# A change to a kernel

A Trainium2 kernel in raw Bass. Each change is traced through the code before it is run; then its result is given, and at the end why.

## The inputs

The reference program's inputs, by name, type and shape:

~~~text
x: float32 [8, 256, 128]
ctx_768: float32 [8, 256, 96]
L0_xattn_W_Q: float32 [128, 128]
L0_xattn_W_K: float32 [96, 128]
L0_xattn_W_V: float32 [96, 128]
L0_xattn_W_O: float32 [128, 128]
L0_xattn_ln_lat_g: float32 [128]
L0_xattn_ln_lat_b: float32 [128]
L0_xattn_ln_in_g: float32 [96]
L0_xattn_ln_in_b: float32 [96]
L0_ffn_W_r: float32 [128, 128]
L0_ffn_W_k: float32 [128, 128]
L0_ffn_W_v: float32 [128, 128]
L0_ffn_mu_r: float32 [128]
L0_ffn_mu_k: float32 [128]
L1_xattn_Wq: float32 [128, 128]
L1_xattn_bq: float32 [128]
L1_xattn_Wk: float32 [96, 128]
L1_xattn_bk: float32 [128]
L1_xattn_Wv: float32 [96, 128]
L1_xattn_bv: float32 [128]
L1_xattn_W1: float32 [128, 256]
L1_xattn_b1: float32 [256]
L1_xattn_W2: float32 [256, 128]
L1_xattn_b2: float32 [128]
L1_ffn_router_w: float32 [8, 128]
L1_ffn_w_gate: float32 [8, 256, 128]
L1_ffn_w_up: float32 [8, 256, 128]
L1_ffn_w_down: float32 [8, 128, 256]
L2_xattn_Wq: float32 [128, 128]
L2_xattn_bq: float32 [128]
L2_xattn_Wk: float32 [96, 128]
L2_xattn_bk: float32 [128]
L2_xattn_Wv: float32 [96, 128]
L2_xattn_bv: float32 [128]
L2_xattn_Wo: float32 [128, 128]
L2_xattn_bo: float32 [128]
L2_ffn_ln_g: float32 [128]
L2_ffn_ln_b: float32 [128]
L2_ffn_rW: float32 [128, 8]
L2_ffn_rb: float32 [8]
L2_ffn_W1: float32 [8, 128, 256]
L2_ffn_b1: float32 [8, 256]
L2_ffn_W2: float32 [8, 256, 128]
L2_ffn_b2: float32 [8, 128]
L3_xattn_ln1_g: float32 [128]
L3_xattn_ln1_b: float32 [128]
L3_xattn_ln2_g: float32 [96]
L3_xattn_ln2_b: float32 [96]
L3_xattn_Wq: float32 [128, 128]
L3_xattn_bq: float32 [128]
L3_xattn_Wk: float32 [96, 128]
L3_xattn_bk: float32 [128]
L3_xattn_Wv: float32 [96, 128]
L3_xattn_bv: float32 [128]
L3_xattn_Wo: float32 [128, 128]
L3_xattn_bo: float32 [128]
L3_ffn_gate_w: float32 [8, 128]
L3_ffn_w1: float32 [8, 128, 128]
L3_ffn_w2: float32 [8, 128, 128]
L3_ffn_w3: float32 [8, 128, 128]
L3_ffn_w1s: float32 [1, 128, 128]
L3_ffn_w2s: float32 [1, 128, 128]
L3_ffn_w3s: float32 [1, 128, 128]
~~~

## The kernel

This version passes the check below. Parts that the changes do not touch are left out, as marked.

~~~python
from contextlib import ExitStack
import concourse.bass as bass
from concourse import mybir
import numpy as np
F32 = mybir.dt.float32
BF16 = mybir.dt.bfloat16
F16 = mybir.dt.float16
ALU = mybir.AluOpType
ACT = mybir.ActivationFunctionType
AX = mybir.AxisListType.X
P = 128
B = 8
T = 256
D = 128
C = 96
NT = B * T // P
EPS = 1e-5
NBLK = 4
BLK = B * T // NBLK
BT = BLK // P
E = 8
# ... lines 22 to 28 left out
PACKS = {
# ... lines 30 to 41 left out
STAGES = [s for s in PACKS if s != "consts"]
ATT = ("att0", "att1", "att2")
MOE = ("moe1", "moe2", "moe3")
# ... lines 45 to 49 left out
H = HEADS
# ... lines 51 to 65 stand in the diff
    "qk_ready": ALL_ATT,
# ... lines 67 to 98 left out
    "rden_ready": {"att3": (1, 8)},
# ... lines 100 to 114 stand in the diff
    "y_psum": {"moe1": (8, 4), "moe2": (8, 4), "moe3": (9, 4)},
# ... lines 116 to 126 left out
    def done(self, name, stage, b, k=None):
# ... lines 128 to 138 left out
def build(nc, args, out):
    counts = Counts()
    done = counts.done
    with ExitStack() as ctx:
        def sb(name, shape, dt=F32):
            return ctx.enter_context(nc.sbuf_tensor(name, shape, dt))
        sem = {name: ctx.enter_context(nc.semaphore(name)) for name in EVENTS}
        loaded = {name: ctx.enter_context(nc.semaphore(f"loaded_{name}")) for name in (*PACKS, "x", "ctx", "ctxt")}
# ... lines 147 to 151 left out
        wt_out = ctx.enter_context(nc.semaphore("wt_out"))
        scale_in = [ctx.enter_context(nc.semaphore(f"scale_in{i}")) for i in range(2)]
        stored = ctx.enter_context(nc.semaphore("stored"))
        x_sb = sb("x_sb", [P, NT, D])
# ... lines 156 to 162 left out
        def par(stage, name, rows=P):
            at = 0
            for n, w in PACKS[stage]:
                if n == name:
                    return pack[stage][0:rows, at:at + w]
                at += w
            raise KeyError(name)
        ident = par("consts", "ident")
        ident16 = sb("ident16", [P, P], BF16)
        index8 = par("consts", "index")
        stats = sb("stats", [P, NT, 6])
        moments = sb("moments", [P, NT, 2])
        var_eps = sb("var_eps", [P, 2, NT])
        rstd = sb("rstd", [P, 2, NT])
        neghalf = sb("neghalf", [P, 2, NT])
        z = sb("z", [P, NT, D])
        zt = sb("zt", [P, B, 1 + T])
# ... lines 180 to 200 left out
        lg = sb("lg", [P, NT, E])
        rt = [sb(f"rt{i}", [P, NT, E]) for i in range(3)]
        rs = [sb(f"rs{i}", [P, NT]) for i in range(4)]
        weights = sb("weights", [P, NT, E])
        wt = sb("wt", [E, B * T])
# ... lines 206 to 217 left out
        scratch = nc.dram_tensor("weights_t", (E, B * T), F32, kind="Internal").ap()
        ps = ctx.enter_context(nc.psum_tensor("ps", [P, 8, 512], F32))
        TURN, SIDE = 4, 7
# ... lines 221 to 238 left out
        def wait_sums(eng, s, a, u):
# ... lines 240 to 245 stand in the diff
            value = done(name, stage, b, k)
            if isinstance(value, int) and value <= 0:
                return
# ... lines 249 to 254 stand in the diff
                eng.wait_ge(sem["x_updated"], done("x_updated", prev, 99))
# ... lines 256 to 271 left out
        def _(sp):
# ... lines 273 to 281 left out
            for s in ATT:
                nh, dh = H[s], D // H[s]
                if s == "att2":
                    sp.wait_ge(sem["x_updated"], done("x_updated", "moe1", 99))
                    sp.dma_start(pack["moe2"][:, 0:cols["moe2"]], args["moe2"]).then_inc(loaded["moe2"], 16)
                for step in range(B + 1):
# ... lines 288 to 302 left out
                    if valid(m):
                        wait(sp, "maxt_ready", s, m)
                        wait(sp, "cols_psum", s, m - 3)
                        sp.dma_start(stack[m % 3][MAXROW:MAXROW + 3, 0:nh, 0, :], maxt[0:3 * nh, :])\
# ... lines 307 to 320 stand in the diff
                        wait(sp, "zs_ready", "moe3", (n - 2) // E, (n - 2) % E)
                    src = scratch[e:e + 1, blk * BLK:(blk + 1) * BLK].broadcast_to([P, BLK])
                    sp.dma_start(scale_sb[:, n % 2, :], src).then_inc(scale_in[n % 2], 16)
# ... lines 324 to 328 left out
        def _(dve):
# ... lines 330 to 346 left out
                last.then_inc(sem["stats_taken"], 1)
# ... lines 348 to 350 left out
                last.then_inc(sem["moments_ready"], 1)
            def apply_norm(s, n, context):
# ... lines 353 to 360 left out
                if context:
                    for t in range(2):
                        cn = ctx_sb[:, 2 * n + t, :]
# ... lines 364 to 400 stand in the diff
                    wait(dve, "cols_psum", prev, 99)
# ... lines 402 to 446 left out
                        .then_inc(sem["x_updated"], 1)
# ... lines 448 to 450 left out
                for step in range(B + 3):
                    p, m, a, d, n = step, step - 1, step - 2, step - 3, step + 1
                    for u in range(nh):
# ... lines 454 to 462 left out
                                                  AX, ALU.max, negate=True).then_inc(sem["max_done"], 1)
# ... lines 464 to 495 left out
                        if valid(d) and u == (10 if s == "att1" else 6):
# ... lines 497 to 506 stand in the diff
                        this, prev = zt[:, 2 * a:2 * a + 2, 1:1 + T], zt[:, 2 * a:2 * a + 2, 0:T]
                        wait(dve, "zt_ready", s, 0, a)
                        wait(dve, "mix_ready", s, a - 1)
                        dve.tensor_tensor(mixd[:, :, :], this, prev, ALU.subtract).then_inc(sem["diff_ready"], 1)
# ... lines 511 to 517 left out
                    if m >= 0:
# ... lines 519 to 523 left out
                        dve.tensor_tensor(xm, xm, gv[:, :].rearrange("p (t c) -> p t c", t=BT), ALU.add)\
                            .then_inc(sem["x_updated"], 1)
# ... lines 526 to 532 stand in the diff
                        wait(dve, "s_psum", s, m)
# ... lines 534 to 539 stand in the diff
                        bv = par(s, "bv").unsqueeze(1).to_broadcast([P, 2, D])
                        dve.tensor_tensor(v2[:, p % 3, :, :], ps[:, 1, 0:2 * D].rearrange("p (t c) -> p t c", t=2), bv,
                                          ALU.add).then_inc(sem["v_ready"], 1)
# ... lines 543 to 550 left out
                    if valid(m):
                        wait(dve, "p_ready", s, m)
                        dve.reciprocal(rden3[:, m % 2, :], den3[:, m % 2, :]).then_inc(sem["rden_ready"], 1)
                    if valid(d):
                        wait(dve, "proj_psum", s, d)
# ... lines 556 to 609 stand in the diff
                dve.tensor_tensor(ht[:, i % 2, 0, :], ps[:, 2 * (i % 2) + 1, :], gated[:, i % 2, :], ALU.mult)\
# ... lines 611 to 619 left out
                last.then_inc(sem["x_updated"], 1)
            def block_of(s, blk, first):
                for e in range(E):
                    if s == "moe1":
                        for c in range(2):
                            wait(dve, "gate_done", s, blk, 2 * e + c)
# ... lines 626 to 641 stand in the diff
                            if i >= 1:
                                mul_h(s, blk, i - 1)
                            if i < E:
                                n = blk * E + i
                                dve.wait_ge(scale_in[n % 2], 16 * (n // 2 + 1))
                                wait(dve, "up_psum", s, blk, i - 1) if i >= 2 else \
                                    wait(dve, "up_psum", s, blk - 1, E - 1 + i)
                                dve.tensor_tensor(zs[:, i % 2, :].rearrange("p (b t) -> p b t", b=2),
# ... lines 650 to 668 stand in the diff
                add_y(s, NBLK - 1, E - 1)
# ... lines 670 to 678 left out
# ... lines 679 to 704 stand in the diff
                wait(pool, "x_updated", s, d - 1)
                bo = par(s, "bo").unsqueeze(1).to_broadcast([P, 2, D])
                pool.tensor_tensor(xb[:, :, :], x_sb[:, 2 * d:2 * d + 2, :], bo, ALU.add).then_inc(sem["xb_ready"], 1)
# ... lines 708 to 713 left out
            for s in STAGES:
                pool.wait_ge(loaded[s], 16)
                if s in ATT:
# ... lines 717 to 725 left out
                    for step in range(B + 3):
                        p, m, a, d, n = step, step - 1, step - 2, step - 3, step + 1
                        for u in range(nh):
# ... lines 729 to 736 left out
                            if u == 2 and valid(p):
                                wait(pool, "qk1_ready", s, p)
# ... lines 739 to 744 stand in the diff
                                wait(pool, "v0_ready", s, p)
                                pool.tensor_tensor(v_rest[:, :, :].rearrange(by_head, h=nh),
                                                   v[:, :, :].rearrange(by_head, h=nh), parts_view(p % 3, s, 0),
                                                   ALU.subtract).then_inc(sem["vrest_ready"], 1)
# ... lines 749 to 754 left out
                if s == "ffn0":
# ... lines 756 to 760 left out
                    for i in range(3):
# ... lines 762 to 768 stand in the diff
                        wait(pool, "proj_psum", s, a - 1)
# ... lines 770 to 775 stand in the diff
            act.wait_ge(const_ready, 1)
            def copy_turned(s, p):
                wait(act, "zt_psum", s, p)
                wait(act, "qk_psum", s, p - 1)
                dst = zt[:, 0, 1:1 + T]
                if s == "att0":
                    wait(act, "v_psum", s, p - 1)
                    nc.scalar.activation(dst, ps[:, TURN, 0:T], ACT.Identity, bias=par(s, "xb"), scale=par(s, "xg"))
                    last = nc.scalar.activation(ct[:, 0, :], ps[0:C, TURN, T:2 * T], ACT.Identity, bias=par(s, "cb", C),
                                                scale=par(s, "cg", C))
# ... lines 786 to 795 stand in the diff
                        last = nc.scalar.activation(dst, src, ACT.Copy)
                    last.then_inc(sem["zt_ready"], 1)
            def attention(s):
# ... lines 799 to 801 left out
                for step in range(B + 3):
# ... lines 803 to 832 left out
                    if valid(m):
# ... lines 834 to 836 left out
                        nc.scalar.activation(maxt[0:3 * nh, :], ps[0:3 * nh, SIDE, 0:T // 2].bitcast(BF16), ACT.Copy)\
# ... lines 838 to 843 stand in the diff
                for a in range(NBLK):
# ... lines 845 to 849 left out
            def single_head():
# ... lines 851 to 853 left out
                for step in range(B + 2):
# ... lines 855 to 861 left out
                                .then_inc(sem["zt_ready"], 1)
# ... lines 863 to 882 left out
                    if valid(d):
# ... lines 884 to 890 stand in the diff
                        wait(act, "up_psum", s, blk, k)
                        if s == "moe1":
                            wait(act, "h_ready", s, blk, k - 2)
                            nc.scalar.activation(gated[:, c, :], ps[:, 2 * c, :], ACT.Silu).then_inc(sem["gate_done"], 1)
                        else:
# ... lines 896 to 909 stand in the diff
                            wait(act, "up_psum", s, blk, i)
# ... lines 911 to 918 stand in the diff
                act.wait_ge(loaded[s], 16)
# ... lines 920 to 928 left out
        def _(pe):
            pe.wait_ge(const_ready, 1)
            def turn(s, p):
                wait(pe, "z_ready", s, p)
                for t in range(2):
                    last = pe.transpose(ps[:, TURN, t * P:(t + 1) * P], z[:, t, :], ident)
                if s == "att0":
# ... lines 936 to 947 stand in the diff
                    last = pe.transpose(ps[:, bank, t * P:(t + 1) * P], o[:, t, :], ident)
                last.then_inc(sem["ot_psum"], 1)
# ... lines 950 to 955 left out
            def attention(s):
# ... lines 957 to 996 left out
                for step in range(B + 3):
# ... lines 998 to 1006 left out
                                .then_inc(sem["qk_psum"], 1)
# ... lines 1008 to 1049 left out
                    if valid(n):
                        wait(pe, "qk_ready", s, p)
                        wait(pe, "hid_ready", s, d) if s == "att1" else wait(pe, "x_updated", s, d)
                        turn(s, n)
# ... lines 1054 to 1059 stand in the diff
                for a in range(NBLK):
# ... lines 1061 to 1073 left out
            def single_head():
# ... lines 1075 to 1080 left out
                    last.then_inc(sem["zt_psum"], 1)
                turn_context(0)
                for step in range(B + 2):
# ... lines 1084 to 1089 left out
                            .then_inc(sem["qk_psum"], 1)
# ... lines 1091 to 1122 left out
                    if valid(d):
                        wait(pe, "ot_ready", s, d - 1)
# ... lines 1125 to 1132 stand in the diff
                        k = 2 * e + c
# ... lines 1134 to 1137 left out
            def block_of(s, blk, first):
                for e in range(E):
                    for c in range(2):
# ... lines 1141 to 1149 stand in the diff
                                             zt[:, bass.ds(2 * blk, 2), 1:1 + T], start=True, stop=True)
                        last.then_inc(sem["up_psum"], 1)
                    if e >= 1:
# ... lines 1153 to 1177 stand in the diff
                                rhs = zs[:, (i - 1) % 2, :] if i else zt[:, 2 * blk:2 * blk + 2, 1:1 + T]
# ... lines 1179 to 1182 left out
                            if i >= 1:
                                q = i - 1
# ... lines 1185 to 1190 stand in the diff
                                                     ht[:, q % 2, 0, t * P:(t + 1) * P],
# ... lines 1192 to 1211 stand in the diff
                    attention(s)
# ... lines 1213 to 1234 left out
        one.update(bq=col(bq), bk=col(bk), bv=row(f[name + "bv"]))
# ... lines 1236 to 1263 left out
    both = {w: np.concatenate([f[n + w], f[n + w + "s"]]).transpose(1, 0, 2).reshape(P, -1) for w in ("w1", "w2", "w3")}
# ... lines 1265 to 1268 left out
        at = 0
# ... lines 1270 to 1289 left out
~~~

## The check

Each version is built for the chip and then run in the instruction-level simulator with its race detector on. The run must end, and the outputs must be finite and agree with the reference within bounds. A version can fail by a data race, a semaphore race, a deadlock, NaN or inf, wrong values, a read of memory that it has not written, or a refusal by the build. The simulator fills memory that was never written with NaN and refuses most reads of bytes that still belong to an earlier tile.

## Change 1, to the kernel above

~~~diff
--- before.py
+++ after.py
@@ -51,15 +51,18 @@
 PER_BATCH = {s: (1, 8) for s in ATT}
 ALL_ATT = {s: (1, 8) for s in (*ATT, "att3")}
 AT_ONCE = ("ffn0", "moe1", "moe2", "att3", "moe3")
+GROUPS = (range(0, NT - BT), range(NT - BT, NT))
+ROUTE_STEPS = {"moe1": 20, "moe2": 21, "moe3": 17}
+NORM_GROUPS = {s: (2 if s in MOE else 1, 1) for s in AT_ONCE}
 EVENTS = {
-    "stats_taken": {**PER_BATCH, **{s: (1, 1) for s in AT_ONCE}},
-    "moments_ready": {**PER_BATCH, **{s: (1, 1) for s in AT_ONCE}},
-    "var_ready": {**PER_BATCH, **{s: (1, 1) for s in AT_ONCE}},
-    "rstd_ready": {**PER_BATCH, **{s: (1, 1) for s in AT_ONCE}},
+    "stats_taken": {**PER_BATCH, **NORM_GROUPS},
+    "moments_ready": {**PER_BATCH, **NORM_GROUPS},
+    "var_ready": {**PER_BATCH, **NORM_GROUPS},
+    "rstd_ready": {**PER_BATCH, **NORM_GROUPS},
     "z_ready": {**PER_BATCH, **{s: (4, 1) for s in AT_ONCE}},
     "zt_psum": {**PER_BATCH, **{s: (4, 1) for s in AT_ONCE}, "att3": (8, 1)},
     "zt_ready": {**PER_BATCH, **{s: (4, 1) for s in AT_ONCE}, "att3": (8, 1)},
-    "x_plus": {"moe2": (1, 1)},
+    "x_plus": {"moe2": (2, 1)},
     "x_updated": {**{s: (1, 8) for s in STAGES}, "ffn0": (1, 4), "moe1": (8, 4), "moe2": (8, 4), "moe3": (1, 4)},
     "qk_psum": ALL_ATT,
     "v_psum": ALL_ATT,
@@ -100,15 +103,15 @@
     "pt_psum": {"att3": (1, 8)},
     "pt_ready": {"att3": (1, 8)},
     "pv_psum": {"att3": (1, 8)},
-    "logits_psum": {s: (1, 1) for s in MOE},
-    "route_steps": {"moe1": (20, 1), "moe2": (21, 1), "moe3": (17, 1)},
-    "route_exp_in": {s: (1, 1) for s in MOE},
-    "route_exp": {s: (1, 1) for s in MOE},
-    "weights_ready": {s: (1, 1) for s in MOE},
-    "wt_psum": {s: (1, 1) for s in ("moe2", "moe3")},
-    "wt_ready": {s: (1, 1) for s in ("moe2", "moe3")},
-    "bias_psum": {"moe2": (1, 1)},
-    "bias_added": {"moe2": (1, 1)},
+    "logits_psum": {s: (2, 1) for s in MOE},
+    "route_steps": {s: (2 * n, 1) for s, n in ROUTE_STEPS.items()},
+    "route_exp_in": {s: (2, 1) for s in MOE},
+    "route_exp": {s: (2, 1) for s in MOE},
+    "weights_ready": {s: (2, 1) for s in MOE},
+    "wt_psum": {s: (4, 1) for s in ("moe2", "moe3")},
+    "wt_ready": {s: (4, 1) for s in ("moe2", "moe3")},
+    "bias_psum": {"moe2": (4, 1)},
+    "bias_added": {"moe2": (4, 1)},
     "up_psum": {"moe1": (16, 4), "moe2": (16, 4), "moe3": (9, 4)},
     "gate_done": {"moe1": (16, 4), "moe3": (9, 4)},
     "h_ready": {"moe1": (16, 4), "moe2": (16, 4), "moe3": (9, 4)},
@@ -240,6 +243,12 @@
             g = a * H[s] + u - RING
             if g >= 0:
                 wait(eng, "sums_done", s, g // H[s], g % H[s])
+        def logits_at(tiles):
+            return ps[:, 1 if tiles[0] in GROUPS[0] else SIDE, tiles[0] * E:(tiles[-1] + 1) * E]
+        def turn_bank(s, i):
+            return (0, 1, 0, 6)[i] if s in MOE else i
+        def wt_bank(s, i):
+            return (2, 3, SIDE, SIDE)[i] if s == "moe3" else SIDE
         def valid(b):
             return 0 <= b < B
         def wait(eng, name, stage, b, k=None):
@@ -249,6 +258,8 @@
             eng.wait_ge(sem[name], value)
         def before(stage):
             return STAGES[STAGES.index(stage) - 1] if STAGES.index(stage) else None
+        def after(stage):
+            return STAGES[STAGES.index(stage) + 1]
         def wait_x(eng, stage):
             prev = before(stage)
             if prev:
@@ -307,14 +318,21 @@
                             .then_inc(maxrow_in[m % 3], 16)
             sp.wait_ge(sem["x_updated"], done("x_updated", "moe2", 99))
             sp.dma_start(pack["moe3"][:, 0:cols["moe3"]], args["moe3"]).then_inc(loaded["moe3"], 16)
-            wait(sp, "wt_ready", "moe3", 0)
-            sp.dma_start(scratch, wt[:, :]).then_inc(wt_out, 16)
+            def spread(first, last):
+                at = slice(first * BLK, (last + 1) * BLK)
+                wait(sp, "wt_ready", "moe3", 0, last)
+                sp.dma_start(scratch[:, at], wt[:, at]).then_inc(wt_out, 16)
+            spread(0, NBLK - 2)
             sp.wait_ge(wt_out, 16)
             def store(blk):
                 wait(sp, "x_updated", "moe3", blk)
                 sp.dma_start(out.rearrange("(n p) d -> p n d", p=P)[:, blk * BT:(blk + 1) * BT, :],
                              x_sb[:, blk * BT:(blk + 1) * BT, :]).then_inc(stored, 16)
             for blk in range(NBLK):
+                if blk == 1:
+                    spread(NBLK - 1, NBLK - 1)
+                if blk == NBLK - 1:
+                    sp.wait_ge(wt_out, 32)
                 for e in range(E):
                     n = blk * E + e
                     if n >= 2:
@@ -364,37 +382,43 @@
                         last = dve.tensor_scalar(cn, cn, moments[:, 2 + t, 0:1], rstd[:, 0, 2 + t:3 + t],
                                                  ALU.subtract, ALU.mult)
                 last.then_inc(sem["z_ready"], 1)
-            def norm_all(s):
-                wait_x(dve, s)
+            def stats_all(s, g=0, tiles=range(NT)):
+                if tiles[-1] == NT - 1:
+                    wait_x(dve, s)
+                else:
+                    wait(dve, "x_updated", before(s), tiles[-1] // 2)
                 wait(dve, "rstd_ready", before(s), 99)
-                for t in range(NT):
+                for t in tiles:
                     last = dve.bn_stats(stats[:, t, :], x_sb[:, t, :])
                 last.then_inc(sem["stats_taken"], 1)
-                wait(dve, "stats_taken", s, 0)
-                for t in range(NT):
+                wait(dve, "stats_taken", s, 0, g)
+                for t in tiles:
                     last = dve.bn_aggr(moments[:, t, :], stats[:, t, :])
                 last.then_inc(sem["moments_ready"], 1)
-                wait(dve, "moments_ready", s, 0)
-                wait(dve, "rstd_ready", s, 0)
+            def apply_all(s, g=0, tiles=range(NT)):
+                wait(dve, "moments_ready", s, 0, g)
+                wait(dve, "rstd_ready", s, 0, g)
                 wait(dve, "zt_psum", before(s), 99)
-                for t in range(NT):
+                for t in tiles:
                     last = dve.tensor_scalar(z[:, t, :], x_sb[:, t, :], moments[:, t, 0:1], rstd[:, 0, t:t + 1],
                                              ALU.subtract, ALU.mult)
                     if t % 4 == 3:
                         last.then_inc(sem["z_ready"], 1)
-            def plus_norm(s):
-                wait(dve, "zt_psum", s, 0)
-                for t in range(NT):
+            def plus_norm(s, g):
+                tiles = GROUPS[g]
+                wait(dve, "zt_psum", s, 0, tiles[-1] // BT)
+                for t in tiles:
                     last = dve.tensor_scalar(z[:, t, :], x_sb[:, t, :], moments[:, t, 0:1], rstd[:, 1, t:t + 1],
                                              ALU.subtract, ALU.mult)
                 last.then_inc(sem["x_plus"], 1)
-                wait(dve, "x_plus", s, 0)
-                for t in range(0, NT, 4):
-                    last = dve.tensor_tensor(x_sb[:, t:t + 4, :], x_sb[:, t:t + 4, :], z[:, t:t + 4, :], ALU.add)
+                wait(dve, "x_plus", s, 0, g)
+                for t in range(tiles[0], tiles[-1], BT):
+                    last = dve.tensor_tensor(x_sb[:, t:t + BT, :], x_sb[:, t:t + BT, :], z[:, t:t + BT, :], ALU.add)
             def attention(s):
                 nh, dh = H[s], D // H[s]
                 context = s == "att0"
                 bias = s != "att0"
+                nxt = after(s)
                 dve.wait_ge(loaded[s], 16)
                 if s != "att0":
                     prev = ATT[ATT.index(s) - 1]
@@ -497,10 +521,17 @@
                             residual(d)
                         if valid(n) and u == nh - 2:
                             apply_norm(s, n, context)
+                        if nxt in MOE and step == B + 1 and u == 1:
+                            stats_all(nxt, 0, GROUPS[0])
+                        if nxt in MOE and step == B + 1 and u == 4:
+                            apply_all(nxt, 0, GROUPS[0])
+                        if nxt in MOE and step == B + 2 and u == 1:
+                            route_logits(nxt, 0)
             def token_mix():
                 s = "ffn0"
                 dve.wait_ge(loaded[s], 16)
-                norm_all(s)
+                stats_all(s)
+                apply_all(s)
                 for step in range(NBLK + 1):
                     a, m = step, step - 1
                     if a < NBLK:
@@ -526,7 +557,8 @@
             def single_head():
                 s = "att3"
                 dve.wait_ge(loaded[s], 16)
-                norm_all(s)
+                stats_all(s)
+                apply_all(s)
                 for step in range(B + 2):
                     p, m, d = step, step - 1, step - 2
                     if valid(m):
@@ -534,6 +566,10 @@
                         dve.tensor_reduce(negmax[:, :, 0:1].rearrange("p t h -> p (t h)"),
                                           ps[:, 2, :].rearrange("p (t k) -> p t k", t=2), AX, ALU.max, negate=True)\
                             .then_inc(sem["smax_ready"], 1)
+                    if step == B:
+                        stats_all("moe3", 0, GROUPS[0])
+                    if step == B + 1:
+                        route_logits("moe3", 0)
                     if valid(p):
                         wait(dve, "v_psum", s, p)
                         wait(dve, "pv_psum", s, p - 3)
@@ -556,54 +592,82 @@
                         wait(dve, "xb_ready", s, d)
                         dve.tensor_tensor(x_sb[:, 2 * d:2 * d + 2, :], ps[:, 6, 0:2 * D].rearrange("p (t c) -> p t c", t=2),
                                           xb[:, :, :], ALU.add).then_inc(sem["x_updated"], 1)
-            def route(s):
-                k = [0]
+                    if step == B:
+                        apply_all("moe3", 0, GROUPS[0])
+            steps_taken = {}
+            def router_of(s, g):
+                ts = slice(GROUPS[g][0], GROUPS[g][-1] + 1)
+                n = len(GROUPS[g])
                 def chain(ins):
+                    k = steps_taken.get(s, 0)
                     ins.then_inc(sem["route_steps"], 1)
-                    wait(dve, "route_steps", s, 0, k[0])
-                    k[0] += 1
+                    wait(dve, "route_steps", s, 0, k)
+                    steps_taken[s] = k + 1
                 def over(a):
-                    return a.unsqueeze(2).to_broadcast([P, NT, E])
-                idx = index8.unsqueeze(1).to_broadcast([P, NT, E])
-                lp = ps[:, SIDE, 0:NT * E].rearrange("p (n e) -> p n e", e=E)
-                wait(dve, "logits_psum", s, 0)
+                    return a.unsqueeze(2).to_broadcast([P, n, E])
+                return (chain, over, index8.unsqueeze(1).to_broadcast([P, n, E]), lg[:, ts, :],
+                        [r[:, ts, :] for r in rt], [r[:, ts] for r in rs], weights[:, ts, :])
+            def route_logits(s, g):
+                chain, over, idx, lgg, rtg, rsg, wg = router_of(s, g)
+                lp = logits_at(GROUPS[g]).rearrange("p (n e) -> p n e", e=E)
+                wait(dve, "logits_psum", s, 0, g)
                 if s == "moe2":
-                    chain(dve.tensor_tensor(lg[:, :, :], lp, par(s, "rb").unsqueeze(1).to_broadcast([P, NT, E]), ALU.add))
+                    rb = par(s, "rb").unsqueeze(1).to_broadcast([P, len(GROUPS[g]), E])
+                    chain(dve.tensor_tensor(lgg, lp, rb, ALU.add))
                 else:
-                    chain(dve.tensor_copy(lg[:, :, :], lp))
-                chain(dve.tensor_reduce(rs[0][:, :], lg[:, :, :], AX, ALU.max))
-                dve.tensor_tensor(rt[0][:, :, :], lg[:, :, :], over(rs[0][:, :]), ALU.subtract).then_inc(sem["route_exp_in"], 1)
-                wait(dve, "route_exp", s, 0)
-                e_all = lg
-                chain(dve.tensor_reduce(rs[0][:, :], e_all[:, :, :], AX, ALU.add))
-                chain(dve.reciprocal(rs[3][:, :], rs[0][:, :]))
+                    chain(dve.tensor_copy(lgg, lp))
+                chain(dve.tensor_reduce(rsg[0], lgg, AX, ALU.max))
+                dve.tensor_tensor(rtg[0], lgg, over(rsg[0]), ALU.subtract).then_inc(sem["route_exp_in"], 1)
+            def route_pick(s, g):
+                chain, over, idx, e_all, rtg, rsg, wg = router_of(s, g)
+                wait(dve, "route_exp", s, 0, g)
+                chain(dve.tensor_reduce(rsg[0], e_all, AX, ALU.add))
+                chain(dve.reciprocal(rsg[3], rsg[0]))
                 src = e_all
                 for r in range(2):
-                    chain(dve.tensor_reduce(rs[1][:, :], src[:, :, :], AX, ALU.max))
-                    chain(dve.tensor_tensor(rt[1][:, :, :], src[:, :, :], over(rs[1][:, :]), ALU.is_equal))
-                    chain(dve.tensor_tensor(rt[1][:, :, :], rt[1][:, :, :], idx, ALU.mult))
-                    chain(dve.tensor_reduce(rs[2][:, :], rt[1][:, :, :], AX, ALU.min))
-                    mask = rt[2] if r == 0 else rt[1]
-                    chain(dve.tensor_tensor(mask[:, :, :], over(rs[2][:, :]), idx, ALU.is_equal))
+                    chain(dve.tensor_reduce(rsg[1], src, AX, ALU.max))
+                    chain(dve.tensor_tensor(rtg[1], src, over(rsg[1]), ALU.is_equal))
+                    chain(dve.tensor_tensor(rtg[1], rtg[1], idx, ALU.mult))
+                    chain(dve.tensor_reduce(rsg[2], rtg[1], AX, ALU.min))
+                    chain(dve.tensor_tensor(rtg[2 - r], over(rsg[2]), idx, ALU.is_equal))
                     if r == 0:
-                        chain(dve.scalar_tensor_tensor(out=rt[0][:, :, :], in0=rt[2][:, :, :], scalar=-2.0,
-                                                       in1=e_all[:, :, :], op0=ALU.mult, op1=ALU.add))
-                        src = rt[0]
-                chain(dve.tensor_tensor(rt[2][:, :, :], rt[2][:, :, :], rt[1][:, :, :], ALU.add))
-                chain(dve.tensor_tensor(rt[2][:, :, :], rt[2][:, :, :], e_all[:, :, :], ALU.mult))
+                        chain(dve.scalar_tensor_tensor(out=rtg[0], in0=rtg[2], scalar=-2.0, in1=e_all,
+                                                       op0=ALU.mult, op1=ALU.add))
+                        src = rtg[0]
+            def route_weights(s, g):
+                chain, over, idx, e_all, rtg, rsg, wg = router_of(s, g)
+                chain(dve.tensor_tensor(rtg[2], rtg[2], rtg[1], ALU.add))
+                chain(dve.tensor_tensor(rtg[2], rtg[2], e_all, ALU.mult))
                 if s == "moe3":
-                    dve.tensor_tensor(weights[:, :, :], rt[2][:, :, :], over(rs[3][:, :]), ALU.mult)\
-                        .then_inc(sem["weights_ready"], 1)
+                    dve.tensor_tensor(wg, rtg[2], over(rsg[3]), ALU.mult).then_inc(sem["weights_ready"], 1)
                 else:
-                    chain(dve.tensor_tensor(rt[2][:, :, :], rt[2][:, :, :], over(rs[3][:, :]), ALU.mult))
-                    chain(dve.tensor_reduce(rs[0][:, :], rt[2][:, :, :], AX, ALU.add))
+                    chain(dve.tensor_tensor(rtg[2], rtg[2], over(rsg[3]), ALU.mult))
+                    chain(dve.tensor_reduce(rsg[0], rtg[2], AX, ALU.add))
                     if s == "moe2":
-                        chain(dve.tensor_scalar(rs[0][:, :], rs[0][:, :], 1e-8, None, ALU.max))
-                    chain(dve.reciprocal(rs[1][:, :], rs[0][:, :]))
-                    dve.tensor_tensor(weights[:, :, :], rt[2][:, :, :], over(rs[1][:, :]), ALU.mult)\
-                        .then_inc(sem["weights_ready"], 1)
-                assert k[0] == EVENTS["route_steps"][s][0]
-                wait(dve, "weights_ready", s, 0)
+                        chain(dve.tensor_scalar(rsg[0], rsg[0], 1e-8, None, ALU.max))
+                    chain(dve.reciprocal(rsg[1], rsg[0]))
+                    dve.tensor_tensor(wg, rtg[2], over(rsg[1]), ALU.mult).then_inc(sem["weights_ready"], 1)
+                assert steps_taken[s] == (g + 1) * ROUTE_STEPS[s]
+                wait(dve, "weights_ready", s, 0, g)
+            def add_bias_of_block(i):
+                s = "moe2"
+                wait(dve, "bias_psum", s, 0, i)
+                wait(dve, "x_updated", s, 0, i + 2)
+                xs = x_sb[:, i * BT:(i + 1) * BT, :]
+                dve.tensor_tensor(xs, xs, ps[:, 6, :].rearrange("p (t c) -> p t c", t=BT), ALU.add)\
+                    .then_inc(sem["bias_added"], 1)
+                wait(dve, "bias_added", s, 0, i)
+            def beside_first_block(s, e):
+                if e == 1:
+                    if s == "moe2":
+                        plus_norm(s, 1)
+                    route_logits(s, 1)
+                if e == 3:
+                    route_pick(s, 1)
+                if e == 4:
+                    route_weights(s, 1)
+                if s == "moe2" and e >= 4:
+                    add_bias_of_block(e - 4)
             def mul_h(s, blk, i):
                 wait(dve, "gate_done", s, blk, i)
                 wait(dve, "y_psum", s, blk, i - 2)
@@ -626,16 +690,24 @@
                             wait(dve, "y_psum", s, blk, e - 2)
                             dve.tensor_tensor(ht[:, e % 2, c, :], ps[:, 2 * c + 1, :], gated[:, c, :], ALU.mult)\
                                 .then_inc(sem["h_ready"], 1)
+                    if first and e == 0:
+                        route_pick(s, 0)
+                        route_weights(s, 0)
                     if e >= 1:
                         add_y(s, blk, e - 1)
                     elif not first:
                         add_y(s, blk - 1, E - 1)
+                    if first:
+                        beside_first_block(s, e)
             def experts(s):
                 dve.wait_ge(loaded[s], 16)
-                norm_all(s)
+                if s == "moe3":
+                    route_pick(s, 0)
+                    route_weights(s, 0)
+                stats_all(s, 1, GROUPS[1])
+                apply_all(s, 1, GROUPS[1])
                 if s == "moe2":
-                    plus_norm(s)
-                route(s)
+                    plus_norm(s, 0)
                 if s == "moe3":
                     for blk in range(NBLK):
                         for i in range(E + 1):
@@ -650,19 +722,14 @@
                                                   zt[:, 2 * blk:2 * blk + 2, 1:1 + T],
                                                   scale_sb[:, n % 2, :].rearrange("p (b t) -> p b t", b=2), ALU.mult)\
                                     .then_inc(sem["zs_ready"], 1)
+                            if blk == 0:
+                                beside_first_block(s, i)
                         mul_h(s, blk, E)
                         wait(dve, "y_psum", s, blk)
                         xs = x_sb[:, blk * BT:(blk + 1) * BT, :]
                         dve.tensor_tensor(xs, xs, ps[:, 4 + blk % 2, :].rearrange("p (t c) -> p t c", t=BT), ALU.add)\
                             .then_inc(sem["x_updated"], 1)
                     return
-                if s == "moe2":
-                    wait(dve, "bias_psum", s, 0)
-                    for blk in range(NBLK):
-                        xs = x_sb[:, blk * BT:(blk + 1) * BT, :]
-                        last = dve.tensor_tensor(xs, xs, ps[:, blk, :].rearrange("p (t c) -> p t c", t=BT), ALU.add)
-                    last.then_inc(sem["bias_added"], 1)
-                    wait(dve, "bias_added", s, 0)
                 block_of(s, 0, True)
                 with dve.Fori(1, NBLK) as blk:
                     block_of(s, blk, False)
@@ -679,26 +746,35 @@
         @block.gpsimd
         def _(pool):
             pool.wait_ge(const_ready, 1)
+            def make_rstd_all(s, g=0, tiles=range(NT)):
+                wait(pool, "moments_ready", s, 0, g)
+                wait(pool, "z_ready", before(s), 99)
+                wait(pool, "x_plus", "moe2", 99) if s == "att3" else None
+                ts = slice(tiles[0], tiles[-1] + 1)
+                a, b = (1.0 + EPS, EPS * EPS) if s in ("moe2", "att3") else (1.0, EPS)
+                last = pool.tensor_scalar(var_eps[:, 0, ts], moments[:, ts, 1], a, b, ALU.mult, ALU.add)
+                rows = 1
+                if s == "moe2":
+                    last = pool.tensor_scalar(var_eps[:, 1, ts], moments[:, ts, 1], 1.0, EPS, ALU.mult, ALU.add)
+                    rows = 2
+                last.then_inc(sem["var_ready"], 1)
+                wait(pool, "var_ready", s, 0, g)
+                pool.tensor_tensor(rstd[:, 0:rows, ts], var_eps[:, 0:rows, ts], neghalf[:, 0:rows, ts], ALU.pow)\
+                    .then_inc(sem["rstd_ready"], 1)
             def make_rstd(s, n, context):
                 wait(pool, "moments_ready", s, n)
                 wait(pool, "z_ready", s, n - 1)
                 if n == 0 and before(s):
                     wait(pool, "z_ready", before(s), 99)
-                wait(pool, "x_plus", "moe2", 0) if s == "att3" else None
-                c = 2 if s in ATT else NT
-                twice = s in ("att0", "moe2", "att3")
-                a, b = (1.0 + EPS, EPS * EPS) if twice else (1.0, EPS)
+                c = 2
+                a, b = (1.0 + EPS, EPS * EPS) if s == "att0" else (1.0, EPS)
                 last = pool.tensor_scalar(var_eps[:, 0, 0:c], moments[:, 0:c, 1], a, b, ALU.mult, ALU.add)
                 if context:
                     last = pool.tensor_scalar(var_eps[:, 0, 2:4], moments[:, 2:4, 1], 1.0, EPS, ALU.mult, ALU.add)
                     c = 4
-                rows = 1
-                if s == "moe2":
-                    last = pool.tensor_scalar(var_eps[:, 1, :], moments[:, :, 1], 1.0, EPS, ALU.mult, ALU.add)
-                    rows = 2
                 last.then_inc(sem["var_ready"], 1)
                 wait(pool, "var_ready", s, n)
-                pool.tensor_tensor(rstd[:, 0:rows, 0:c], var_eps[:, 0:rows, 0:c], neghalf[:, 0:rows, 0:c], ALU.pow)\
+                pool.tensor_tensor(rstd[:, 0, 0:c], var_eps[:, 0, 0:c], neghalf[:, 0, 0:c], ALU.pow)\
                     .then_inc(sem["rstd_ready"], 1)
             def add_bias(s, d):
                 wait_x(pool, s)
@@ -739,6 +815,8 @@
                                 wait(pool, "qkrest_ready", s, p)
                                 pool.tensor_tensor(qk_parts[:, 2:6:3, :], qk_rest[:, :, :], qk_parts[:, 1:6:3, :],
                                                    ALU.subtract).then_inc(sem["qk2_ready"], 1)
+                            if u == 3 and after(s) in MOE and step == B + 1:
+                                make_rstd_all(after(s), 0, GROUPS[0])
                             if u == 3 and valid(d) and s != "att0":
                                 add_bias(s, d)
                             if u == 5 and valid(p):
@@ -762,7 +840,10 @@
                         last = pool.memset(stack[i][MAXROW:MAXROW + 3, 8:16, 1, :], 1.0)
                     last.then_inc(maxrow_ones, 1)
                     pool.wait_ge(maxrow_ones, 3)
-                make_rstd(s, 0, False)
+                if s in MOE:
+                    make_rstd_all(s, 1, GROUPS[1])
+                else:
+                    make_rstd_all(s)
                 if s == "ffn0":
                     for a in range(NBLK):
                         wait(pool, "gate_ready", s, a)
@@ -770,6 +851,8 @@
                         pool.tensor_tensor(kact[:, :], krelu[:, :], krelu[:, :], ALU.mult).then_inc(sem["kact_ready"], 1)
                 if s == "att3":
                     for d in range(B):
+                        if d == B - 2:
+                            make_rstd_all("moe3", 0, GROUPS[0])
                         add_bias(s, d)
         @block.scalar
         def _(act):
@@ -786,10 +869,14 @@
                 else:
                     last = nc.scalar.activation(dst, ps[:, TURN, 0:T], ACT.Copy)
                 last.then_inc(sem["zt_ready"], 1)
-            def copy_all(s):
-                for i in range(4):
+            def copy_all(s, chunks=range(4)):
+                if s in MOE and chunks[0] == 0:
+                    act.wait_ge(loaded[s], 16)
+                for i in chunks:
                     wait(act, "zt_psum", s, 0, i)
-                    dst, src = zt[:, 2 * i:2 * i + 2, 1:1 + T], ps[:, i, :].rearrange("p (b t) -> p b t", b=2)
+                    wait(act, "qk_psum", before(s), 99) if s in MOE else None
+                    dst = zt[:, 2 * i:2 * i + 2, 1:1 + T]
+                    src = ps[:, turn_bank(s, i), :].rearrange("p (b t) -> p b t", b=2)
                     if s in ("moe2", "att3"):
                         last = nc.scalar.activation(dst, src, ACT.Identity, bias=par(s, "xb"), scale=par(s, "xg"))
                     else:
@@ -838,6 +925,30 @@
                             .then_inc(sem["maxt_ready"], 1)
                     if valid(n):
                         copy_turned(s, n)
+                    if after(s) in MOE and step == B + 1:
+                        copy_all(after(s), range(3))
+                    if after(s) in MOE and step == B + 2:
+                        route_exp(after(s), 0)
+            def route_exp(s, g):
+                ts = slice(GROUPS[g][0], GROUPS[g][-1] + 1)
+                wait(act, "route_exp_in", s, 0, g)
+                nc.scalar.activation(lg[:, ts, :], rt[0][:, ts, :], ACT.Exp).then_inc(sem["route_exp"], 1)
+            def copy_weights(s, i):
+                wait(act, "wt_psum", s, 0, i)
+                nc.scalar.activation(wt[:, i * BLK:(i + 1) * BLK], ps[0:E, wt_bank(s, i), :], ACT.Copy)\
+                    .then_inc(sem["wt_ready"], 1)
+            def beside_first_block(s, e):
+                if e == 0 and s == "moe3":
+                    for i in range(NBLK - 1):
+                        copy_weights(s, i)
+                if e == 0:
+                    copy_all(s, range(3, 4))
+                if e == 2:
+                    route_exp(s, 1)
+                if s == "moe2" and 3 <= e < 3 + NBLK:
+                    copy_weights(s, e - 3)
+                if s == "moe3" and e == 5:
+                    copy_weights(s, NBLK - 1)
             def token_mix():
                 s = "ffn0"
                 copy_all(s)
@@ -884,7 +995,11 @@
                         wait(act, "ot_psum", s, d)
                         wait(act, "proj_psum", s, d - 1)
                         nc.scalar.activation(ot[:, :], ps[:, 5, 0:T], ACT.Copy).then_inc(sem["ot_ready"], 1)
-            def block_of(s, blk):
+                    if step == B:
+                        copy_all("moe3", range(3))
+                    if step == B + 1:
+                        route_exp("moe3", 0)
+            def block_of(s, blk, first=False):
                 for e in range(E):
                     for c in range(2):
                         k = 2 * e + c
@@ -896,14 +1011,9 @@
                             wait(act, "y_psum", s, blk, e - 2)
                             nc.scalar.activation(ht[:, e % 2, c, :], ps[:, 2 * (e % 2) + c, :], ACT.Gelu,
                                                  bias=par(s, "b1")[:, k:k + 1]).then_inc(sem["h_ready"], 1)
+                    if first:
+                        beside_first_block(s, e)
             def experts(s):
-                copy_all(s)
-                wait(act, "route_exp_in", s, 0)
-                nc.scalar.activation(lg[:, :, :], rt[0][:, :, :], ACT.Exp).then_inc(sem["route_exp"], 1)
-                if s != "moe1":
-                    wait(act, "wt_psum", s, 0)
-                    nc.scalar.activation(wt[:, :].rearrange("e (b t) -> e b t", b=4), ps[0:E, 0:4, :], ACT.Copy)\
-                        .then_inc(sem["wt_ready"], 1)
                 if s == "moe3":
                     for blk in range(NBLK):
                         for i in range(E + 1):
@@ -911,8 +1021,10 @@
                             wait(act, "h_ready", s, blk, i - 2) if i >= 2 else wait(act, "h_ready", s, blk - 1)
                             nc.scalar.activation(gated[:, i % 2, :], ps[:, 2 * (i % 2), :], ACT.Silu)\
                                 .then_inc(sem["gate_done"], 1)
+                            if blk == 0 and i < E:
+                                beside_first_block(s, i)
                     return
-                block_of(s, 0)
+                block_of(s, 0, True)
                 with act.Fori(1, NBLK) as blk:
                     block_of(s, blk)
             for s in STAGES:
@@ -936,12 +1048,52 @@
                     for t in range(2):
                         last = pe.transpose(ps[0:C, TURN, T + t * P:T + (t + 1) * P], ctx_sb[:, 2 * p + t, :], ident)
                 last.then_inc(sem["zt_psum"], 1)
-            def turn_all(s):
-                for i in range(4):
+            def turn_all(s, chunks=range(4)):
+                for i in chunks:
                     wait(pe, "z_ready", s, 0, i)
+                    if s in MOE and i == 2:
+                        wait(pe, "zt_ready", s, 0, 0)
                     for t in range(4):
-                        last = pe.transpose(ps[:, i, t * P:(t + 1) * P], z[:, 4 * i + t, :], ident)
+                        last = pe.transpose(ps[:, turn_bank(s, i), t * P:(t + 1) * P], z[:, 4 * i + t, :], ident)
                     last.then_inc(sem["zt_psum"], 1)
+            def logits(s, g):
+                pe.wait_ge(loaded[s], 16)
+                wait(pe, "zt_ready", s, 0, GROUPS[g][-1] // 4)
+                for t in GROUPS[g]:
+                    last = pe.matmul(logits_at([t]), zt[:, t // 2, 1 + (t % 2) * P:1 + (t % 2 + 1) * P],
+                                     par(s, "router"), start=True, stop=True)
+                last.then_inc(sem["logits_psum"], 1)
+            def turn_weights(s, i):
+                wait(pe, "weights_ready", s, 0, 0 if i < NBLK - 1 else 1)
+                if i and wt_bank(s, i) == wt_bank(s, i - 1):
+                    wait(pe, "wt_ready", s, 0, i - 1)
+                for t in range(BT):
+                    last = pe.transpose(ps[0:E, wt_bank(s, i), t * P:(t + 1) * P], weights[:, i * BT + t, :], ident)
+                last.then_inc(sem["wt_psum"], 1)
+            def biases(s, i):
+                wait(pe, "wt_ready", s, 0, i)
+                wait(pe, "bias_added", s, 0, i - 1) if i else wait(pe, "zt_ready", s, 0)
+                for t in range(BT):
+                    last = pe.matmul(ps[:, 6, t * D:(t + 1) * D], wt[:, (i * BT + t) * P:(i * BT + t + 1) * P],
+                                     par(s, "b2", E), start=True, stop=True)
+                last.then_inc(sem["bias_psum"], 1)
+            def beside_first_block(s, e):
+                if e == 0 and s == "moe3":
+                    for i in range(NBLK - 1):
+                        turn_weights(s, i)
+                if e == 0:
+                    turn_all(s, range(3, 4))
+                if e == 1:
+                    if s == "moe3":
+                        wait(pe, "wt_ready", s, 0, NBLK - 2)
+                    logits(s, 1)
+                if s == "moe2" and 3 <= e < 3 + NBLK:
+                    wait(pe, "route_exp_in", s, 0, 1)
+                    turn_weights(s, e - 3)
+                if s == "moe2" and e >= 4:
+                    biases(s, e - 4)
+                if s == "moe3" and e == 5:
+                    turn_weights(s, NBLK - 1)
             def turn_o(s, d, bank):
                 wait(pe, "o_ready", s, d)
                 for t in range(2):
@@ -1054,6 +1206,10 @@
                     if valid(a):
                         for h in range(nh - LAG, nh):
                             sums(a, h)
+                    if after(s) in MOE and step == B + 1:
+                        wait(pe, "max_done", s, 99)
+                        turn_all(after(s), range(3))
+                        logits(after(s), 0)
             def token_mix():
                 s = "ffn0"
                 turn_all(s)
@@ -1125,8 +1281,13 @@
                         turn_o(s, d, 5)
                         wait(pe, "x_updated", s, d - 1)
                         project_o(s, d, 6)
+                    if step == B:
+                        turn_all("moe3", range(3))
+                        logits("moe3", 0)
             def down(s, blk, e):
                 wait(pe, "h_ready", s, blk, 2 * e + 1)
+                if isinstance(blk, int) and blk == 0 and e == 0:
+                    wait_x(pe, s)
                 wait(pe, "x_updated", s, blk, e - 2)
                 for t in range(BT):
                     for c in range(2):
@@ -1141,9 +1302,13 @@
                         k = 2 * e + c
                         if s == "moe1":
                             wait(pe, "h_ready", s, blk, k - 2)
+                            if first and k == 0:
+                                wait(pe, "route_exp_in", s, 0, 0)
                             products = (("wg", 2 * c), ("wu", 2 * c + 1))
                         else:
                             wait(pe, "h_ready", s, blk, k - 4)
+                            if first and k == 0:
+                                wait(pe, "route_exp_in", s, 0, 0)
                             products = (("w1", 2 * (e % 2) + c),)
                         for name, bank in products:
                             last = pe.matmul(ps[:, bank, :], par(s, name)[:, k * P:(k + 1) * P],
@@ -1153,25 +1318,18 @@
                         down(s, blk, e - 1)
                     elif not first:
                         down(s, blk - 1, E - 1)
+                    if first:
+                        beside_first_block(s, e)
             def experts(s):
-                turn_all(s)
-                for i in range(4):
-                    wait(pe, "zt_ready", s, 0, i)
-                    for t in range(4 * i, 4 * i + 4):
-                        last = pe.matmul(ps[:, SIDE, t * E:(t + 1) * E], zt[:, t // 2, 1 + (t % 2) * P:1 + (t % 2 + 1) * P],
-                                         par(s, "router"), start=True, stop=True)
-                last.then_inc(sem["logits_psum"], 1)
-                if s != "moe1":
-                    wait(pe, "weights_ready", s, 0)
-                    for t in range(NT):
-                        last = pe.transpose(ps[0:E, t // 4, (t % 4) * P:(t % 4 + 1) * P], weights[:, t, :], ident)
-                    last.then_inc(sem["wt_psum"], 1)
-                    wait(pe, "wt_ready", s, 0)
                 if s == "moe3":
                     for blk in range(NBLK):
                         for i in range(E + 2):
                             if i <= E:
                                 w = E if i == 0 else i - 1
+                                if blk == 0 and i == 0:
+                                    wait(pe, "route_exp_in", s, 0, 0)
+                                if blk == 0 and i == 1:
+                                    wait(pe, "wt_ready", s, 0, 1)
                                 wait(pe, "h_ready", s, blk, i - 2) if i >= 2 else wait(pe, "h_ready", s, blk - 1)
                                 if i:
                                     wait(pe, "zs_ready", s, blk, i - 1)
@@ -1185,6 +1343,7 @@
                                 w = E if q == 0 else q - 1
                                 wait(pe, "h_ready", s, blk, q)
                                 if q == 0:
+                                    wait_x(pe, s) if blk == 0 else None
                                     wait(pe, "x_updated", s, blk - 2)
                                 for t in range(BT):
                                     last = pe.matmul(ps[:, 4 + blk % 2, t * D:(t + 1) * D],
@@ -1192,20 +1351,17 @@
                                                      par(s, "w2")[:, w * P:(w + 1) * P], start=(q == 0 and t == 0),
                                                      stop=(q == E), skip_group_check=True)
                                 last.then_inc(sem["y_psum"], 1)
+                            if blk == 0 and i < E:
+                                beside_first_block(s, i)
                     return
-                if s == "moe2":
-                    for t in range(NT):
-                        last = pe.matmul(ps[:, t // BT, (t % BT) * D:(t % BT + 1) * D], wt[:, t * P:(t + 1) * P],
-                                         par(s, "b2", E), start=True, stop=True)
-                    last.then_inc(sem["bias_psum"], 1)
-                    wait(pe, "bias_added", s, 0)
                 block_of(s, 0, True)
                 with pe.Fori(1, NBLK) as blk:
                     block_of(s, blk, False)
                 down(s, NBLK - 1, E - 1)
             for s in STAGES:
                 pe.wait_ge(loaded[s], 16)
-                wait_x(pe, s)
+                if s not in MOE:
+                    wait_x(pe, s)
                 if s == "att1":
                     pe.wait_ge(loaded["ctxt"], 16)
                 if s in ATT:
~~~

### Trace

1. Hunks in order.
 - EVENTS: norm and route events split in two for MOE; `wt_*` and `bias_*` become four; `x_plus` becomes two.
 - Helpers: `logits_at` (bank 1 or 7), `turn_bank` (0,1,0,6), `wt_bank` (moe3 2,3,7,7; otherwise 7), `after`.
 - SP: `spread` writes `scratch` in two DMAs, with `wt_out` at 16 and 32.
 - DVE: `norm_all` splits into `stats_all` and `apply_all`; `plus_norm` runs per group; group 0 work moves into the last attention steps; the router splits in three; `add_bias_of_block` and `beside_first_block` are new.
 - Pool: `make_rstd_all` on tile slices.
 - ACT: `copy_all` in chunks, `route_exp`, `copy_weights`.
 - PE: `turn_all`, `logits`, `turn_weights`, `biases`; `wait_x` moves to the first `down`.

2. Route counts. `GROUPS` is tiles 0..11 and 12..15. `route_logits` chains 2. `route_pick` chains 2+5+1+5 = 13. `route_weights` chains 2 for moe3, 5 for moe1, 6 for moe2. The totals 17, 20 and 21 match `ROUTE_STEPS`. Each stage calls logits 0, pick 0, weights 0, then logits 1, pick 1, weights 1, so `assert steps_taken[s] == (g + 1) * ROUTE_STEPS[s]` holds. `z_ready` increments at t = 3, 7, 11, then 15: four.

3. Group 0 statistics inside attention. At step 9, u=1, `wait(dve, "x_updated", before(s), 11 // 2)` asks for batch 5. Step 8 handled d=5, and step 9 writes only batch 6 (tiles 12, 13) later. Pool makes rstd at u=3, before `add_bias(6)`; DVE needs it at u=4 and needs `xb_ready` 6 only at u=6 or 10. No cycle. `z` is free by `wait(dve, "zt_psum", before(s), 99)`.

4. In att3, can Pool block DVE? DVE at step 8 emits `stats_all("moe3", 0)` before residual 6. Pool at d=6 waits for those moments, then adds bias 6. DVE then does residual 6 and `apply_all`. PE turns at the end of step 8, ACT copies at the end of step 8, and DVE reads logits at step 9. Every wait points backward.

5. Writes to `zt` while att3 is still running. The Q products read `zt`, and `copy_all` waits for `qk_psum`. DVE waited `v_psum` for batch 7 at step 7, and `apply_all` at step 8 releases the PE transposes that release ACT. The chain closes it.

6. Banks 0 and 1 at the turn. In attention, PE has issued the last `sums` for batch 7 and waits `max_done` 99. The bank map of the scores and sums is left out, so it is not decided here. In att3, bank 1 held V, read by DVE at step 7 before the `z_ready` that PE awaits. Chunk 2 reuses bank 0 behind `wait(pe, "zt_ready", s, 0, 0)`. Logits in bank 1 follow `zt_ready` chunk 2, so chunk 1 is already copied.

7. First expert products. PE no longer runs `wait_x` at the stage head. Bank 1 is protected by `wait(pe, "route_exp_in", s, 0, 0)`, which comes after DVE read the logits. Output banks are protected by `wait_x` in `down` at e=0, and in moe3 at q=0. Chunk 3 in bank 6 waits `z_ready` 3, which follows DVE's `wait_x`; in att3, bank 6 is the projection bank that DVE has then read.

8. moe1 and moe2 first block, by hand. e=0: PE products, then turn chunk 3; ACT activations, then copy chunk 3; DVE pick 0, weights 0. e=1: PE `down(0)`, then `logits(s, 1)` in bank 7; DVE `add_y(0)`, then `route_logits(s, 1)`. e=2: ACT `route_exp(1)`. e=3: DVE pick 1. e=4: DVE weights 1. For ACT at e=2, PE's moe1 products need `h_ready` 2, which DVE gives at e=1. No cycle.

9. moe2 weights and biases. All four `wt` chunks use bank 7: chunk 0 at e=3 waits `route_exp_in` group 1, later ones wait `wt_ready` i-1. `biases(i)` runs at e=4..7 in bank 6 after `wt_ready` i and `bias_added` i-1; the first waits for all of `zt_ready`. At e=5, PE needs `bias_added` 0, which DVE emits at e=4 after `y_psum` 3 and `bias_psum` 0, both issued by PE at e=4. Chunk 3 at e=6 needs weights 1, from DVE e=4. It proceeds.

10. Is there an unguarded read after write in `add_bias_of_block(0)`? It waits `x_updated` k=2, inclusive, while at e=4 `add_y(3)` has just written block 0 of `x_sb`. The named wait misses it. However, `if e == 4: route_weights(s, 1)` runs between, with several later DVE instructions whose semaphores DVE waits for. The Trainium skill describes the VectorE queue as strict FIFO, and says a semaphore or one intervening DVE op removes the stale read measured; here there are several ops and waits on the last. For i=1..3 the blocks differ from block 0. `bias_added` then guards `add_y(4)`.

11. `plus_norm`. Group 0 waits `zt_psum` chunk 2, then overwrites z and adds to x. Its last adds carry no increment, but the `route_pick(s, 0)` chain follows before `add_y(0)`. Group 1 runs at e=1 after `zt_psum` chunk 3, and the `route_logits` chain follows. Pool's att3 rstd waits `x_plus` 99, both groups.

12. moe3. PE i=0 runs the products, then turns weight chunks 0..2 into banks 2, 3, 7 after `weights_ready` group 0. ACT copies them after its first Silu. i=1 waits `wt_ready` 1, which frees banks 2 and 3. `logits(s, 1)` waits `wt_ready` 2 for bank 7; chunk 3 at e=5 waits `weights_ready` group 1, after DVE read those logits. SP's first spread waits only `wt_ready` 2, so `zs_ready` 0 can come and PE i=1 proceeds.

13. Scratch and `wt_out`. The first DMA covers columns 0..1535 and is waited at 16 before any read. The second is issued at blk 1 after `wt_ready` 3, which ACT gives at i=5 of block 0. Block 3 reads only after 32. Two increments, in sequence, with a wait between.

14. Loads. `logits` waits `loaded[s]` on PE and `copy_all` waits it on ACT. DVE reads moe2's `rb` before its own load wait, but after `logits_psum`, which PE gave after that load. moe3's pack load needs only moe2's last `x_updated`, so it is not behind att3.

15. Weighing. The riskiest access is the bias add into block 0 of `x_sb`, closed by the route chain at e=4. The early bank 0..3 writes beside the attention tail are closed as far as printed lines go by `max_done`, the preceding sums and `route_exp_in`, and the output banks by `wait_x` in `down`; some bank numbers are left out. No cycle or count error was found. The forecast is a pass, with residual risk of a bank race.

Verdict before the run: it passes the check (chance of passing: 75 in 100).

### Result

The version passed the check.

## Why change 1 passed

A near version failed with a data race:

~~~text
PsumBankConflict: PSUM bank conflict (core 0): DVE READ(ps) and the earlier PE WRITE(ps) both use PSUM bank 7, partitions 0-31, and nothing orders them: the earlier instruction is PE instruction #2614 and engine DVE is only synchronized with PE instructions through #2612.
Prior Instruction I-10765 :  PE Matmult out=[dt.float32@ps_set+3712:[[4096, 128], [1, 128]]] in=[dt.float32@pack_consts_set:[[136, 128], [1, 128]], dt.float32@o_set+128:[[256, 128], [1, 128]]] start_tensor_calc=True stop_tensor_calc=True is_transpose=True tile_size=(128, 128) tile_position=(0, 0)  update:S[ot_psum]++1
[cut]
~~~

From that version to this one:

~~~diff
--- before.py
+++ after.py
@@ -245,6 +245,5 @@
                 wait(eng, "sums_done", s, g // H[s], g % H[s])
         def logits_at(tiles):
-            at = 512 - NT * E
-            return ps[:, SIDE, at + tiles[0] * E:at + (tiles[-1] + 1) * E]
+            return ps[:, 1 if tiles[0] in GROUPS[0] else SIDE, tiles[0] * E:(tiles[-1] + 1) * E]
         def turn_bank(s, i):
             return (0, 1, 0, 6)[i] if s in MOE else i
@@ -1305,10 +1304,10 @@
                             wait(pe, "h_ready", s, blk, k - 2)
                             if first and k == 0:
-                                wait(pe, "zt_ready", s, 0, 2)
+                                wait(pe, "route_exp_in", s, 0, 0)
                             products = (("wg", 2 * c), ("wu", 2 * c + 1))
                         else:
                             wait(pe, "h_ready", s, blk, k - 4)
                             if first and k == 0:
-                                wait(pe, "zt_ready", s, 0, 2)
+                                wait(pe, "route_exp_in", s, 0, 0)
                             products = (("w1", 2 * (e % 2) + c),)
                         for name, bank in products:
@@ -1329,5 +1328,5 @@
                                 w = E if i == 0 else i - 1
                                 if blk == 0 and i == 0:
-                                    wait(pe, "zt_ready", s, 0, 2)
+                                    wait(pe, "route_exp_in", s, 0, 0)
                                 if blk == 0 and i == 1:
                                     wait(pe, "wt_ready", s, 0, 1)
~~~

The easiest place to break is the PSUM bank of the early logits. `route_logits(nxt, 0)` reads them on DVE at `step == B + 2 and u == 1`, while PE is still turning the last batch's output. `logits_at` keeps group 0 apart: `ps[:, 1 if tiles[0] in GROUPS[0] else SIDE, ...]`.

The near version put group 0 in `SIDE`. Its message names a PE transpose of `o` at `ps_set+3712`. That is 7 × 512 + 128, so bank 7, and it updates `ot_psum`. The DVE read is likely the one in `route_logits`. DVE is ordered only through PE #2612, likely the last logits matmul; the named transpose, #2614, follows. The columns differ, but the message counts the bank, and the PSUM skill page says that a different address in one bank and quadrant still collides.

Moving to bank 1 creates a new duty, because the first expert products write banks 0 to 3. The changed waits, `wait(pe, "route_exp_in", s, 0, 0)`, hold PE until DVE has taken the logits; the former `zt_ready` wait did not show that read. Group 1 may stay in bank 7: its chunk 3 follows DVE's `wait_x`. In the kernel before the change, PE issued the logits in `experts(s)`, behind the attention tail.

On a chip. No chip run of this version is shown, and a pass in the simulator leaves that open.

The trace in hindsight. The forecast was right. Step 7 came nearest: it closes the reuse of bank 1 by `wait(pe, "route_exp_in", s, 0, 0)`. 

The trace did not ask why group 0 left `SIDE`, and never set DVE's read at the last attention step against PE's transposes of `o` in bank 7. Step 15 ranked the bias add as riskiest instead. Step 6 rested on a left-out bank map for the scores and sums and left it undecided; step 15 carried that as residual risk. The pass settles that doubt for the simulator only, and likewise the same-queue bias add of step 10.

To carry over. When a later stage's PSUM reads are moved beside the tail of an earlier stage, list every bank that the other engines still write or read in that tail, whichever columns they use. Then check that the next writer of the newly chosen bank waits for the read and not only for the reader's inputs.
